# A change to a kernel

A Trainium2 kernel in Tile. Each change is traced through the code before it is run; then its result is given, and at the end why.

## The kernel

This version passes the check below.

~~~python
from contextlib import ExitStack
from itertools import zip_longest
import numpy as np
import concourse.bass as bass
import concourse.tile as tile
from concourse import mybir
from concourse.bass import ts
from concourse.masks import make_identity
from concourse._compat import with_exitstack
F32 = mybir.dt.float32
AF = mybir.ActivationFunctionType
ALU = mybir.AluOpType
AX = mybir.AxisListType
P = 128
PATCH, STRIDE = 16, 8
NF = PATCH // 2 + 1
EPS = 1e-5
TERMS = list(range(NF)) + [NF + f for f in range(1, NF - 1)]
BQ, BK, BV, DEC, G1, B1, G2, B2, MB1, EB1 = 0, 2, 4, 6, 8, 10, 12, 14, 16, 24
@with_exitstack
def vit_tower_kernel(
    ctx: ExitStack,
    tc: tile.TileContext,
    x: bass.AP,
    coef: bass.AP,
    wtok: bass.AP,
    wqkv: bass.AP,
    vecs: bass.AP,
    w1: bass.AP,
    w2: bass.AP,
    mb2: bass.AP,
    rw: bass.AP,
    ew1: bass.AP,
    ew2: bass.AP,
    eb2: bass.AP,
    out: bass.AP,
):
    nc = tc.nc
    B, C, T, V = x.shape
    D = wtok.shape[1]
    H = w1.shape[1]
    E = rw.shape[1]
    N = T // STRIDE
    KD, KH = D // P, H // P
    TT = 4
    BLK = TT * P
    NBLK = V * N // BLK
    NT = len(TERMS)
    J = STRIDE // 2
    const = ctx.enter_context(tc.tile_pool(name="const", bufs=1))
    xpool = ctx.enter_context(tc.tile_pool(name="xp", bufs=1))
    def load_x(b):
        xt = xpool.tile([P, N + 1, J * V], F32, name="xt")
        xv = x[b].rearrange("c (n h j) v -> h c n (j v)", h=2, j=J)
        nq = 4
        for q in range(nq):
            for h in range(2):
                cs = slice(q * (N // nq), (q + 1) * (N // nq))
                nc.sync.dma_start(out=xt[h * C : (h + 1) * C, cs, :], in_=xv[h, :, cs, :])
        for h in range(2):
            nc.sync.dma_start(
                out=xt[h * C : (h + 1) * C, N, :].rearrange("c (j v) -> c j v", j=J),
                in_=x[b, :, T - 1 : T, :].to_broadcast([C, J, V]),
            )
        return xt
    weff = const.tile([P, 8, D], F32)
    with tc.tile_pool(name="prep", bufs=1) as prep:
        cf = prep.tile([P, 8, NT], F32)
        nc.scalar.dma_start(out=cf, in_=coef)
        wf = prep.tile([P, NT, D], F32)
        wv = wtok.rearrange("(r c) d -> c r d", c=C)
        for h in range(2):
            rows = slice(h * C, (h + 1) * C)
            nc.scalar.dma_start(out=wf[rows, 0:NF, :], in_=wv[:, 0:NF, :])
            nc.scalar.dma_start(out=wf[rows, NF:NT, :], in_=wv[:, NF + 1 : 2 * NF - 1, :])
        xt = load_x(0)
        for m in range(8):
            nc.vector.tensor_scalar(weff[:, m, :], wf[:, 0, :], cf[:, m, 0:1], None, ALU.mult)
            for r in range(1, NT):
                nc.vector.scalar_tensor_tensor(
                    weff[:, m, :], wf[:, r, :], cf[:, m, r : r + 1], weff[:, m, :], ALU.mult, ALU.add
                )
    vec = const.tile([P, vecs.shape[1]], F32)
    nc.scalar.dma_start(out=vec, in_=vecs)
    wqkv_sb = const.tile([P, 3, KD, D], F32)
    nc.scalar.dma_start(out=wqkv_sb, in_=wqkv.rearrange("w (k p) d -> p w k d", p=P))
    w1_sb = const.tile([P, KD, H], F32)
    nc.scalar.dma_start(out=w1_sb, in_=w1.rearrange("(k p) h -> p k h", p=P))
    w2_sb = const.tile([P, KH, D], F32)
    nc.scalar.dma_start(out=w2_sb, in_=w2.rearrange("(k p) d -> p k d", p=P))
    rw_sb = const.tile([P, KD, E], F32)
    nc.scalar.dma_start(out=rw_sb, in_=rw.rearrange("(k p) e -> p k e", p=P))
    mb2_sb = const.tile([P, D], F32)
    nc.scalar.dma_start(out=mb2_sb, in_=mb2.partition_broadcast(P))
    eb2_sb = const.tile([E, D], F32)
    nc.scalar.dma_start(out=eb2_sb, in_=eb2)
    ew1_sb = const.tile([P, E, KD, D], F32)
    nc.scalar.dma_start(out=ew1_sb, in_=ew1.rearrange("e (k p) d -> p e k d", p=P))
    ew2_sb = const.tile([P, E, KD, D], F32)
    nc.scalar.dma_start(out=ew2_sb, in_=ew2.rearrange("e (k p) d -> p e k d", p=P))
    ident = const.tile([P, P], F32)
    make_identity(nc, ident)
    mhalf = const.tile([P, TT], F32)
    nc.gpsimd.memset(mhalf, -0.5)
    key0 = const.tile([P, TT, E], F32)
    for e in range(E):
        nc.gpsimd.memset(key0[:, :, e : e + 1], float(E - e))
    one = ctx.enter_context(tc.tile_pool(name="one", bufs=1))
    two = ctx.enter_context(tc.tile_pool(name="two", bufs=2))
    small = ctx.enter_context(tc.tile_pool(name="small", bufs=2))
    p_mm = ctx.enter_context(tc.tile_pool(name="p_mm", bufs=4, space=bass.MemoryType.PSUM))
    p_tm = ctx.enter_context(tc.tile_pool(name="p_tm", bufs=3, space=bass.MemoryType.PSUM))
    p_sm = ctx.enter_context(tc.tile_pool(name="p_sm", bufs=1, space=bass.MemoryType.PSUM))
    def layernorm(dst, src):
        st = small.tile([P, TT, 6], F32, name="st")
        mv = small.tile([P, TT, 2], F32, name="mv")
        for t in range(TT):
            nc.vector.bn_stats(st[:, t, :], src[:, t, :])
            nc.vector.bn_aggr(mv[:, t, :], st[:, t, :])
        rstd = small.tile([P, TT], F32, name="rstd")
        nc.gpsimd.tensor_scalar(rstd, mv[:, :, 1], EPS, None, ALU.add)
        nc.gpsimd.tensor_tensor(rstd, rstd, mhalf, ALU.pow)
        for t in range(TT):
            nc.vector.tensor_scalar(
                dst[:, t, :], src[:, t, :], mv[:, t, 0:1], rstd[:, t : t + 1], ALU.subtract, ALU.mult
            )
    def to_features(dst, src, g=None, b=None):
        for k in range(KD):
            ps = p_mm.tile([P, BLK], F32, name="mm")
            for t in range(TT):
                nc.tensor.transpose(ps[:, ts(t, P)], src[:, t, ts(k, P)], ident)
            if g is None:
                nc.scalar.copy(dst[:, k, :], ps)
            else:
                nc.scalar.activation(
                    dst[:, k, :], ps, AF.Identity, bias=vec[:, b + k : b + k + 1], scale=vec[:, g + k : g + k + 1]
                )
    def feature_mm(w, rhs, m):
        ps = p_mm.tile([P, BLK], F32, name="mm")
        for k in range(KD):
            nc.tensor.matmul(ps, lhsT=w[:, k, ts(m, P)], rhs=rhs[:, k, :], start=k == 0, stop=k == KD - 1)
        return ps
    def attention(state, xt, blk, carry):
        v0, nv = blk * BLK // N, BLK // N
        hF = one.tile([P, KD, BLK], F32, name="ret")
        for k in range(KD):
            ps = p_mm.tile([P, BLK], F32, name="mm")
            for m in range(8):
                n0, j = m // J, m % J
                nc.tensor.matmul(
                    ps,
                    lhsT=weff[:, m, ts(k, P)],
                    rhs=xt[:, n0 : n0 + N, j * V + v0 : j * V + v0 + nv],
                    start=m == 0,
                    stop=m == 7,
                )
            nc.scalar.copy(
                hF[:, k, :].rearrange("p (v n) -> p n v", n=N), ps.rearrange("p (n v) -> p n v", n=N)
            )
        yield
        h = two.tile([P, TT, D], F32, name="h")
        for t2 in range(TT // 2):
            ps = p_tm.tile([P, 2, D], F32, name="tm")
            for i in range(2):
                for k in range(KD):
                    nc.tensor.transpose(ps[:, i, ts(k, P)], hF[:, k, ts(t2 * 2 + i, P)], ident)
            nc.scalar.copy(h[:, ts(t2, 2), :], ps)
        z = one.tile([P, TT, D], F32, name="z")
        layernorm(z, h)
        zz = two.tile([P, TT, D], F32, name="zz")
        layernorm(zz, z)
        yield
        hT = one.tile([P, KD, BLK], F32, name="hT")
        to_features(hT, zz, G1, B1)
        yield
        ks = one.tile([P, KD, BLK], F32, name="ks")
        kv = one.tile([P, KD, BLK], F32, name="kv")
        mem = one.tile([P, KD, BLK], F32, name="mem")
        ret = one.tile([P, KD, BLK], F32, name="ret")
        for m in range(KD):
            at = slice(m, m + 1)
            pk = feature_mm(wqkv_sb[:, 1], hT, m)
            nc.scalar.activation(ks[:, m, :], pk, AF.Identity, bias=vec[:, BK + m : BK + m + 1])
            pv = feature_mm(wqkv_sb[:, 2], hT, m)
            nc.vector.scalar_tensor_tensor(
                kv[:, m, :], pv, vec[:, BV + m : BV + m + 1], ks[:, m, :], ALU.add, ALU.mult
            )
            nc.vector.tensor_tensor_scan(
                mem[:, m, :],
                vec[:, DEC + m : DEC + m + 1].to_broadcast([P, BLK]),
                kv[:, m, :],
                0.0 if blk == 0 else carry[:, at],
                ALU.mult,
                ALU.add,
            )
            nc.vector.tensor_copy(carry[:, at], mem[:, m, BLK - 1 : BLK])
            pq = feature_mm(wqkv_sb[:, 0], hT, m)
            nc.vector.scalar_tensor_tensor(
                ret[:, m, :], pq, vec[:, BQ + m : BQ + m + 1], mem[:, m, :], ALU.add, ALU.mult
            )
        yield
        for t2 in range(TT // 2):
            ps = p_tm.tile([P, 2, D], F32, name="tm")
            for i in range(2):
                for k in range(KD):
                    nc.tensor.transpose(ps[:, i, ts(k, P)], ret[:, k, ts(t2 * 2 + i, P)], ident)
            nc.vector.tensor_tensor(z[:, ts(t2, 2), :], ps, z[:, ts(t2, 2), :], ALU.add)
        zz = two.tile([P, TT, D], F32, name="zz")
        layernorm(zz, z)
        for t in range(TT):
            nc.gpsimd.tensor_tensor(h[:, t, :], h[:, t, :], z[:, t, :], ALU.add)
            nc.gpsimd.tensor_tensor(h[:, t, :], h[:, t, :], mb2_sb, ALU.add)
        yield
        hT = one.tile([P, KD, BLK], F32, name="hT")
        to_features(hT, zz, G2, B2)
        yield
        aT = one.tile([P, KH, BLK], F32, name="aT")
        for m in range(KH):
            ps = feature_mm(w1_sb, hT, m)
            nc.scalar.activation(aT[:, m, :], ps, AF.Relu, bias=vec[:, MB1 + m : MB1 + m + 1])
        yield
        for t2 in range(TT // 2):
            ps = p_tm.tile([P, 2, D], F32, name="tm")
            for i in range(2):
                for k in range(KH):
                    nc.tensor.matmul(
                        ps[:, i, :],
                        lhsT=aT[:, k, ts(t2 * 2 + i, P)],
                        rhs=w2_sb[:, k, :],
                        start=k == 0,
                        stop=k == KH - 1,
                    )
            nc.vector.tensor_tensor(h[:, ts(t2, 2), :], ps, h[:, ts(t2, 2), :], ALU.add)
        tok = two.tile([P, TT, D], F32, name="zz")
        layernorm(tok, h)
        nc.gpsimd.tensor_tensor(h, h, tok, ALU.add)
        yield
        tokT = two.tile([P, KD, BLK], F32, name="tokT")
        to_features(tokT, tok)
        comb = two.tile([P, TT, E], F32, name="comb")
        route(comb, tokT)
        state.update(h=h, tokT=tokT, comb=comb)
    def route(comb, tokT):
        ps = p_sm.tile([P, TT, E], F32, name="sm")
        for t in range(TT):
            for k in range(KD):
                nc.tensor.matmul(
                    ps[:, t, :], lhsT=tokT[:, k, ts(t, P)], rhs=rw_sb[:, k, :], start=k == 0, stop=k == KD - 1
                )
        shape = [P, TT, E]
        def wide(a):
            return a.unsqueeze(2).to_broadcast(shape)
        lg = small.tile(shape, F32, name="lg")
        top = small.tile([P, TT], F32, name="top")
        nc.vector.tensor_copy(lg, ps)
        nc.vector.tensor_reduce(top, lg, AX.X, ALU.max)
        nc.vector.tensor_tensor(lg, lg, wide(top), ALU.subtract)
        ex = small.tile(shape, F32, name="ex")
        nc.scalar.activation(ex, lg, AF.Exp)
        key = small.tile(shape, F32, name="key")
        oh1 = small.tile(shape, F32, name="oh1")
        nc.vector.scalar_tensor_tensor(key, lg, 0.0, key0, ALU.is_equal, ALU.mult)
        nc.vector.tensor_reduce(top, key, AX.X, ALU.max)
        nc.vector.tensor_tensor(oh1, key, wide(top), ALU.is_equal)
        nc.vector.scalar_tensor_tensor(lg, oh1, -3.0e38, lg, ALU.mult, ALU.add)
        nc.vector.tensor_reduce(top, lg, AX.X, ALU.max)
        nc.vector.tensor_tensor(key, lg, wide(top), ALU.is_equal)
        nc.vector.tensor_tensor(key, key, key0, ALU.mult)
        nc.vector.tensor_reduce(top, key, AX.X, ALU.max)
        nc.vector.tensor_tensor(key, key, wide(top), ALU.is_equal)
        nc.vector.tensor_tensor(oh1, oh1, key, ALU.add)
        nc.vector.tensor_tensor(ex, ex, oh1, ALU.mult)
        nc.vector.tensor_reduce(top, ex, AX.X, ALU.add)
        nc.vector.reciprocal(top, top)
        nc.vector.tensor_tensor(comb, ex, wide(top), ALU.mult)
    def experts(h, tokT, comb, b, blk):
        def hidden(e):
            ge = two.tile([P, KD, BLK], F32, name="ge")
            for m in range(KD):
                ps = feature_mm(ew1_sb[:, e], tokT, m)
                c = EB1 + e * KD + m
                nc.scalar.activation(ge[:, m, :], ps, AF.Gelu, bias=vec[:, c : c + 1])
            return ge
        ge = hidden(0)
        yield
        ps = p_sm.tile([E, BLK], F32, name="sm")
        for t in range(TT):
            nc.tensor.transpose(ps[:, ts(t, P)], comb[:, t, :], ident)
        combT = one.tile([E, BLK], F32, name="combT")
        nc.vector.tensor_copy(combT, ps)
        ge_next = hidden(1)
        for t2 in range(TT // 2):
            ps = p_tm.tile([P, 2, D], F32, name="tm")
            for i in range(2):
                nc.tensor.matmul(
                    ps[:, i, :], lhsT=combT[:, ts(t2 * 2 + i, P)], rhs=eb2_sb, start=True, stop=True
                )
            nc.vector.tensor_tensor(h[:, ts(t2, 2), :], ps, h[:, ts(t2, 2), :], ALU.add)
        for e in range(E):
            for t2 in range(TT // 2):
                ps = p_tm.tile([P, 2, D], F32, name="tm")
                for i in range(2):
                    for k in range(KD):
                        nc.tensor.matmul(
                            ps[:, i, :],
                            lhsT=ge[:, k, ts(t2 * 2 + i, P)],
                            rhs=ew2_sb[:, e, k, :],
                            start=k == 0,
                            stop=k == KD - 1,
                        )
                for i in range(2):
                    t = t2 * 2 + i
                    nc.vector.scalar_tensor_tensor(
                        h[:, t, :], ps[:, i, :], comb[:, t, e : e + 1], h[:, t, :], ALU.mult, ALU.add
                    )
            ge = ge_next
            if e + 2 < E:
                ge_next = hidden(e + 2)
            if e < E - 1:
                yield
        nc.sync.dma_start(out=out[b, ts(blk, BLK), :].rearrange("(t p) d -> p t d", p=P), in_=h)
    before = iter(())
    for b in range(B):
        if b:
            xt = load_x(b)
        carry = one.tile([P, KD], F32, name="carry")
        for blk in range(NBLK):
            state = {}
            for _ in zip_longest(before, attention(state, xt, blk, carry)):
                pass
            before = experts(b=b, blk=blk, **state)
    for _ in before:
        pass
def _dft():
    t = np.arange(PATCH)[:, None]
    f = np.arange(NF)[None, :]
    a = 2 * np.pi * ((t * f) % PATCH) / PATCH
    full = np.concatenate([np.cos(a), -np.sin(a)], axis=1) / np.sqrt(PATCH)
    full = full[:, TERMS].reshape(2, 2, 4, len(TERMS)).transpose(1, 0, 2, 3).reshape(2, 8, len(TERMS))
    return np.ascontiguousarray(np.repeat(full, 64, axis=0).astype(np.float32))
def kernel(**inputs):
    import concourse.bacc as bacc
    from concourse.bass_utils import run_bass_kernel_spmd
    a = {k.removeprefix("L0_"): np.asarray(v) for k, v in inputs.items()}
    def columns(v):
        return v.reshape(-1, P).T
    vecs = [
        columns(a[n])
        for n in (
            "attn_bq",
            "attn_bk",
            "attn_bv",
            "attn_decay",
            "attn_ln1_g",
            "attn_ln1_b",
            "attn_ln2_g",
            "attn_ln2_b",
            "attn_b1",
            "ffn_b1",
        )
    ]
    given = {
        "x": a["x"],
        "coef": _dft(),
        "wtok": a["tok_W"].T,
        "wqkv": np.stack([a["attn_Wq"].T, a["attn_Wk"].T, a["attn_Wv"].T]),
        "vecs": np.concatenate(vecs, axis=1),
        "w1": a["attn_W1"].T,
        "w2": a["attn_W2"].T,
        "mb2": a["attn_b2"],
        "rw": a["ffn_router_w"].T,
        "ew1": a["ffn_w1"],
        "ew2": a["ffn_w2"],
        "eb2": a["ffn_b2"],
    }
    B, C, T, V = a["x"].shape
    nc = bacc.Bacc("TRN2", target_bir_lowering=False, num_devices=1)
    arrays, args = {}, []
    for name, v in given.items():
        arrays[f"in_{name}"] = np.ascontiguousarray(v)
        args.append(nc.dram_tensor(f"in_{name}", v.shape, F32, kind="ExternalInput").ap())
    shape = (B, V * (T // STRIDE), a["tok_W"].shape[0])
    args.append(nc.dram_tensor("out_0", shape, F32, kind="ExternalOutput").ap())
    with tile.TileContext(nc) as tc:
        vit_tower_kernel(tc, *args)
    r = run_bass_kernel_spmd(nc, [arrays], core_ids=[0])
    return r.results[0]["out_0"]
~~~

## The check

Each version is built for the chip and then run in the instruction-level simulator with its race detector on. The run must end, and the outputs must be finite and agree with the reference within bounds. A version can fail by a data race, a semaphore race, a deadlock, NaN or inf, wrong values, a read of memory that it has not written, or a refusal by the build. The simulator fills memory that was never written with NaN and refuses most reads of bytes that still belong to an earlier tile. Tile gives a tile its slot at its first write; tiles of one tag take their slots in the order in which the code first writes them, while other ready work may be reordered; a deadlock over slots is found when the kernel is built.

## Change 1, to the kernel above

~~~diff
--- before.py
+++ after.py
@@ -8,6 +8,7 @@
 from concourse.masks import make_identity
 from concourse._compat import with_exitstack
 F32 = mybir.dt.float32
+I32 = mybir.dt.int32
 AF = mybir.ActivationFunctionType
 ALU = mybir.AluOpType
 AX = mybir.AxisListType
@@ -30,9 +31,8 @@
     w2: bass.AP,
     mb2: bass.AP,
     rw: bass.AP,
-    ew1: bass.AP,
-    ew2: bass.AP,
-    eb2: bass.AP,
+    wex: bass.AP,
+    route_c: bass.AP,
     out: bass.AP,
 ):
     nc = tc.nc
@@ -46,6 +46,14 @@
     BLK = TT * P
     NBLK = V * N // BLK
     NT = len(TERMS)
+    S = 2 * P
+    TOK = V * N
+    NTILE = 2 * TOK // S + E - 1
+    REG = TOK + S
+    SPARE = NTILE - 2 * TOK // S
+    ROWS = E * REG + SPARE * S
+    SMAX = TOK // S
+    NW = wex.shape[1]
     J = STRIDE // 2
     const = ctx.enter_context(tc.tile_pool(name="const", bufs=1))
     xpool = ctx.enter_context(tc.tile_pool(name="xp", bufs=1))
@@ -92,12 +100,8 @@
     nc.scalar.dma_start(out=rw_sb, in_=rw.rearrange("(k p) e -> p k e", p=P))
     mb2_sb = const.tile([P, D], F32)
     nc.scalar.dma_start(out=mb2_sb, in_=mb2.partition_broadcast(P))
-    eb2_sb = const.tile([E, D], F32)
-    nc.scalar.dma_start(out=eb2_sb, in_=eb2)
-    ew1_sb = const.tile([P, E, KD, D], F32)
-    nc.scalar.dma_start(out=ew1_sb, in_=ew1.rearrange("e (k p) d -> p e k d", p=P))
-    ew2_sb = const.tile([P, E, KD, D], F32)
-    nc.scalar.dma_start(out=ew2_sb, in_=ew2.rearrange("e (k p) d -> p e k d", p=P))
+    rc = const.tile([P, 2, P], F32)
+    nc.scalar.dma_start(out=rc, in_=route_c)
     ident = const.tile([P, P], F32)
     make_identity(nc, ident)
     mhalf = const.tile([P, TT], F32)
@@ -105,7 +109,22 @@
     key0 = const.tile([P, TT, E], F32)
     for e in range(E):
         nc.gpsimd.memset(key0[:, :, e : e + 1], float(E - e))
+    first = const.tile([P, E], F32)
+    for e in range(E):
+        nc.gpsimd.memset(first[:, e : e + 1], float(e * REG))
+    steps_f = const.tile([P, SMAX], F32)
+    for j in range(SMAX):
+        nc.gpsimd.memset(steps_f[:, j : j + 1], float(j * S))
+    zero = const.tile([P, S * D // P], F32)
+    nc.gpsimd.memset(zero, 0.0)
+    tile_f = const.tile([1, NTILE], F32)
+    for t in range(NTILE):
+        nc.gpsimd.memset(tile_f[:, t : t + 1], float(t))
+    ones_e = const.tile([P, E], F32)
+    nc.gpsimd.memset(ones_e, 1.0)
+    dram = ctx.enter_context(tc.tile_pool(name="dram", bufs=1, space=bass.MemoryType.DRAM))
     one = ctx.enter_context(tc.tile_pool(name="one", bufs=1))
+    ex3 = ctx.enter_context(tc.tile_pool(name="ex3", bufs=3))
     two = ctx.enter_context(tc.tile_pool(name="two", bufs=2))
     small = ctx.enter_context(tc.tile_pool(name="small", bufs=2))
     p_mm = ctx.enter_context(tc.tile_pool(name="p_mm", bufs=4, space=bass.MemoryType.PSUM))
@@ -140,7 +159,7 @@
         for k in range(KD):
             nc.tensor.matmul(ps, lhsT=w[:, k, ts(m, P)], rhs=rhs[:, k, :], start=k == 0, stop=k == KD - 1)
         return ps
-    def attention(state, xt, blk, carry):
+    def attention(xt, blk, carry, g):
         v0, nv = blk * BLK // N, BLK // N
         hF = one.tile([P, KD, BLK], F32, name="ret")
         for k in range(KD):
@@ -175,7 +194,6 @@
         yield
         ks = one.tile([P, KD, BLK], F32, name="ks")
         kv = one.tile([P, KD, BLK], F32, name="kv")
-        mem = one.tile([P, KD, BLK], F32, name="mem")
         ret = one.tile([P, KD, BLK], F32, name="ret")
         for m in range(KD):
             at = slice(m, m + 1)
@@ -186,17 +204,17 @@
                 kv[:, m, :], pv, vec[:, BV + m : BV + m + 1], ks[:, m, :], ALU.add, ALU.mult
             )
             nc.vector.tensor_tensor_scan(
-                mem[:, m, :],
+                ks[:, m, :],
                 vec[:, DEC + m : DEC + m + 1].to_broadcast([P, BLK]),
                 kv[:, m, :],
                 0.0 if blk == 0 else carry[:, at],
                 ALU.mult,
                 ALU.add,
             )
-            nc.vector.tensor_copy(carry[:, at], mem[:, m, BLK - 1 : BLK])
+            nc.vector.tensor_copy(carry[:, at], ks[:, m, BLK - 1 : BLK])
             pq = feature_mm(wqkv_sb[:, 0], hT, m)
             nc.vector.scalar_tensor_tensor(
-                ret[:, m, :], pq, vec[:, BQ + m : BQ + m + 1], mem[:, m, :], ALU.add, ALU.mult
+                ret[:, m, :], pq, vec[:, BQ + m : BQ + m + 1], ks[:, m, :], ALU.add, ALU.mult
             )
         yield
         for t2 in range(TT // 2):
@@ -235,12 +253,11 @@
         layernorm(tok, h)
         nc.gpsimd.tensor_tensor(h, h, tok, ALU.add)
         yield
-        tokT = two.tile([P, KD, BLK], F32, name="tokT")
+        tokT = one.tile([P, KD, BLK], F32, name="tokT")
         to_features(tokT, tok)
-        comb = two.tile([P, TT, E], F32, name="comb")
-        route(comb, tokT)
-        state.update(h=h, tokT=tokT, comb=comb)
-    def route(comb, tokT):
+        route(blk, tok, tokT, g)
+        nc.sync.dma_start(out=g["hbuf"][ts(blk, BLK), :].rearrange("(t p) d -> p t d", p=P), in_=h)
+    def route(blk, tok, tokT, g):
         ps = p_sm.tile([P, TT, E], F32, name="sm")
         for t in range(TT):
             for k in range(KD):
@@ -255,82 +272,215 @@
         nc.vector.tensor_copy(lg, ps)
         nc.vector.tensor_reduce(top, lg, AX.X, ALU.max)
         nc.vector.tensor_tensor(lg, lg, wide(top), ALU.subtract)
-        ex = small.tile(shape, F32, name="ex")
-        nc.scalar.activation(ex, lg, AF.Exp)
         key = small.tile(shape, F32, name="key")
-        oh1 = small.tile(shape, F32, name="oh1")
+        oh = small.tile([P, 2, TT, E], F32, name="oh")
         nc.vector.scalar_tensor_tensor(key, lg, 0.0, key0, ALU.is_equal, ALU.mult)
         nc.vector.tensor_reduce(top, key, AX.X, ALU.max)
-        nc.vector.tensor_tensor(oh1, key, wide(top), ALU.is_equal)
-        nc.vector.scalar_tensor_tensor(lg, oh1, -3.0e38, lg, ALU.mult, ALU.add)
-        nc.vector.tensor_reduce(top, lg, AX.X, ALU.max)
-        nc.vector.tensor_tensor(key, lg, wide(top), ALU.is_equal)
+        nc.vector.tensor_tensor(oh[:, 0], key, wide(top), ALU.is_equal)
+        nc.vector.scalar_tensor_tensor(lg, oh[:, 0], -3.0e38, lg, ALU.mult, ALU.add)
+        second = small.tile([P, TT], F32, name="second")
+        nc.vector.tensor_reduce(second, lg, AX.X, ALU.max)
+        nc.vector.tensor_tensor(key, lg, wide(second), ALU.is_equal)
         nc.vector.tensor_tensor(key, key, key0, ALU.mult)
         nc.vector.tensor_reduce(top, key, AX.X, ALU.max)
-        nc.vector.tensor_tensor(key, key, wide(top), ALU.is_equal)
-        nc.vector.tensor_tensor(oh1, oh1, key, ALU.add)
-        nc.vector.tensor_tensor(ex, ex, oh1, ALU.mult)
-        nc.vector.tensor_reduce(top, ex, AX.X, ALU.add)
-        nc.vector.reciprocal(top, top)
-        nc.vector.tensor_tensor(comb, ex, wide(top), ALU.mult)
-    def experts(h, tokT, comb, b, blk):
-        def hidden(e):
-            ge = two.tile([P, KD, BLK], F32, name="ge")
+        nc.vector.tensor_tensor(oh[:, 1], key, wide(top), ALU.is_equal)
+        ex = small.tile([P, TT], F32, name="ex")
+        nc.scalar.activation(ex, second, AF.Exp)
+        nc.vector.tensor_scalar(top, ex, 1.0, None, ALU.add)
+        cs = slice(blk * TT, (blk + 1) * TT)
+        nc.vector.reciprocal(g["cw"][:, 0, cs], top)
+        nc.vector.tensor_tensor(g["cw"][:, 1, cs], g["cw"][:, 0, cs], ex, ALU.mult)
+        both = small.tile(shape, F32, name="both")
+        nc.vector.tensor_tensor(both, oh[:, 0], oh[:, 1], ALU.add)
+        ps = p_sm.tile([P, 2, TT, E], F32, name="sm")
+        for i in range(2):
+            nc.tensor.matmul(ps[:, i], lhsT=rc[:, i, :], rhs=both, start=True, stop=True)
+        before = small.tile(shape, F32, name="before")
+        for t in range(TT):
+            prev = g["cnt"] if t == 0 else before[:, t, :]
+            nc.vector.tensor_tensor(
+                g["cnt"] if t == TT - 1 else before[:, t + 1, :], ps[:, 1, t, :], prev, ALU.add
+            ) if t else (nc.vector.tensor_copy(before[:, 0, :], prev), nc.vector.tensor_tensor(
+                before[:, 1, :], ps[:, 1, 0, :], prev, ALU.add
+            ))
+        nc.vector.tensor_tensor(before, ps[:, 0], before, ALU.add)
+        nc.vector.tensor_tensor(oh, oh, before.unsqueeze(1).to_broadcast([P, 2, TT, E]), ALU.mult)
+        nc.vector.tensor_reduce(g["rowf"][:, :, cs], oh, AX.X, ALU.add)
+        row = small.tile([P, 2, TT], I32, name="row")
+        nc.vector.tensor_copy(row, g["rowf"][:, :, cs])
+        for t in range(TT):
+            for c in range(2):
+                nc.gpsimd.indirect_dma_start(
+                    out=g["xbuf"],
+                    out_offset=bass.IndirectOffsetOnAxis(ap=row[:, c, t : t + 1], axis=0),
+                    in_=tok[:, t, :],
+                    in_offset=None,
+                )
+    def tiles_of(g):
+        n = small.tile([P, E], F32, name="n")
+        nc.vector.tensor_tensor(n, g["cnt"], first, ALU.subtract)
+        more = one.tile([P, E, SMAX], F32, name="more")
+        nc.vector.tensor_tensor(
+            more,
+            n.unsqueeze(2).to_broadcast([P, E, SMAX]),
+            steps_f.unsqueeze(1).to_broadcast([P, E, SMAX]),
+            ALU.is_gt,
+        )
+        nt = small.tile([P, E], F32, name="nt")
+        nc.vector.tensor_reduce(nt, more, AX.X, ALU.add)
+        last = small.tile([P, E], F32, name="last")
+        nc.vector.tensor_tensor_scan(last, ones_e, nt, 0.0, ALU.mult, ALU.add)
+        skip = small.tile([P, E], F32, name="skip")
+        nc.vector.tensor_scalar(skip, nt, -float(S), float(REG), ALU.mult, ALU.add)
+        shape = [1, NTILE, E]
+        past = one.tile(shape, F32, name="past")
+        nc.vector.tensor_tensor(
+            past,
+            tile_f.unsqueeze(2).to_broadcast(shape),
+            last[0:1, :].unsqueeze(1).to_broadcast(shape),
+            ALU.is_ge,
+        )
+        ef = small.tile([1, NTILE], F32, name="ef")
+        nc.vector.tensor_reduce(ef, past, AX.X, ALU.add)
+        nc.vector.tensor_tensor(past, past, skip[0:1, :].unsqueeze(1).to_broadcast(shape), ALU.mult)
+        rf = small.tile([1, NTILE], F32, name="rf")
+        nc.vector.tensor_reduce(rf, past, AX.X, ALU.add)
+        nc.vector.scalar_tensor_tensor(rf, tile_f, float(S), rf, ALU.mult, ALU.add)
+        ends = two.tile([1, E], I32, name="ends")
+        nc.vector.tensor_copy(ends, g["cnt"][0:1, :])
+        for e in range(E):
+            row = nc.sync.value_load(ends[:, e : e + 1], min_val=e * REG, max_val=e * REG + TOK)
+            nc.sync.dma_start(out=g["xbuf"][bass.ds(row, S), :].rearrange("(p c) d -> p (c d)", p=P), in_=zero)
+        table = two.tile([1, 2, NTILE], I32, name="table")
+        nc.vector.tensor_scalar(table[:, 0, :], ef, float(P), float((E - 1) * P), ALU.mult, ALU.min)
+        nc.vector.tensor_copy(table[:, 1, :], rf)
+        NR = 2 * NBLK * TT
+        shape = [P, NR, E - 1]
+        over = one.tile(shape, F32, name="over")
+        rows = g["rowf"].rearrange("p c t -> p (c t)")
+        nc.vector.tensor_tensor(
+            over,
+            rows.unsqueeze(2).to_broadcast(shape),
+            first[:, 1:].unsqueeze(1).to_broadcast(shape),
+            ALU.is_ge,
+        )
+        nc.vector.tensor_tensor(over, over, skip[:, : E - 1].unsqueeze(1).to_broadcast(shape), ALU.mult)
+        less = small.tile([P, NR], F32, name="less")
+        nc.vector.tensor_reduce(less, over, AX.X, ALU.add)
+        nc.vector.tensor_tensor(g["yrow"].rearrange("p c t -> p (c t)"), rows, less, ALU.subtract)
+        return table
+    def experts(g, b):
+        table = tiles_of(g)
+        def load(t):
+            wrow = nc.sync.value_load(table[:, 0, t : t + 1], min_val=0, max_val=(E - 1) * P)
+            row = nc.sync.value_load(table[:, 1, t : t + 1], min_val=0, max_val=ROWS - S)
+            w = ex3.tile([P, NW], F32, name="w")
+            nc.sync.dma_start(out=w, in_=wex[bass.ds(wrow, P), :])
+            xg = ex3.tile([P, 2, D], F32, name="xg")
+            nc.sync.dma_start(
+                out=xg, in_=g["xbuf"][bass.ds(row, S), :].rearrange("(c p) d -> p c d", p=P)
+            )
+            return w, xg
+        def turn(xg):
+            ps = p_mm.tile([P, KD, 2, P], F32, name="mm")
+            for k in range(KD):
+                for c in range(2):
+                    nc.tensor.transpose(ps[:, k, c, :], xg[:, c, ts(k, P)], ident)
+            xT = two.tile([P, KD, S], F32, name="xT")
+            nc.vector.tensor_copy(xT, ps.rearrange("p k c q -> p k (c q)"))
+            return xT
+        def compute(w, xT, t):
+            ge = two.tile([P, KD, S], F32, name="ge")
+            ps = p_mm.tile([P, KD, S], F32, name="mm")
             for m in range(KD):
-                ps = feature_mm(ew1_sb[:, e], tokT, m)
-                c = EB1 + e * KD + m
-                nc.scalar.activation(ge[:, m, :], ps, AF.Gelu, bias=vec[:, c : c + 1])
-            return ge
-        ge = hidden(0)
-        yield
-        ps = p_sm.tile([E, BLK], F32, name="sm")
-        for t in range(TT):
-            nc.tensor.transpose(ps[:, ts(t, P)], comb[:, t, :], ident)
-        combT = one.tile([E, BLK], F32, name="combT")
-        nc.vector.tensor_copy(combT, ps)
-        ge_next = hidden(1)
-        for t2 in range(TT // 2):
+                for k in range(KD):
+                    nc.tensor.matmul(
+                        ps[:, m, :],
+                        lhsT=w[:, k * D + m * P : k * D + (m + 1) * P],
+                        rhs=xT[:, k, :],
+                        start=k == 0,
+                        stop=k == KD - 1,
+                    )
+                nc.scalar.activation(ge[:, m, :], ps[:, m, :], AF.Gelu, bias=w[:, 5 * D + m : 5 * D + m + 1])
+            yield
             ps = p_tm.tile([P, 2, D], F32, name="tm")
-            for i in range(2):
-                nc.tensor.matmul(
-                    ps[:, i, :], lhsT=combT[:, ts(t2 * 2 + i, P)], rhs=eb2_sb, start=True, stop=True
+            for c in range(2):
+                for k in range(KD):
+                    nc.tensor.matmul(
+                        ps[:, c, :],
+                        lhsT=ge[:, k, ts(c, P)],
+                        rhs=w[:, (2 + k) * D : (3 + k) * D],
+                        start=k == 0,
+                        stop=k == KD - 1,
+                    )
+            y = two.tile([P, 2, D], F32, name="y")
+            nc.vector.tensor_tensor(y, ps, w[:, 4 * D : 5 * D].unsqueeze(1).to_broadcast([P, 2, D]), ALU.add)
+            nc.sync.dma_start(
+                out=g["ybuf"][ts(t, S), :].rearrange("(c p) d -> p c d", p=P), in_=y
+            )
+        ahead = [load(0), load(1)]
+        yield
+        w, xg = ahead.pop(0)
+        xT = turn(xg)
+        for t in range(NTILE):
+            steps = compute(w, xT, t)
+            next(steps)
+            if t + 2 < NTILE:
+                ahead.append(load(t + 2))
+            if t + 1 < NTILE:
+                w, xg = ahead.pop(0)
+                xT = turn(xg)
+            yield
+            for _ in steps:
+                pass
+        for blk in range(NBLK):
+            yield
+            h = one.tile([P, TT, D], F32, name="hc")
+            rows = ts(blk, BLK)
+            nc.sync.dma_start(out=h, in_=g["hbuf"][rows, :].rearrange("(t p) d -> p t d", p=P))
+            for t in range(TT):
+                at = blk * TT + t
+                for c in range(2):
+                    yg = small.tile([P, D], F32, name=f"yg{c}")
+                    nc.gpsimd.indirect_dma_start(
+                        out=yg,
+                        out_offset=None,
+                        in_=g["ybuf"],
+                        in_offset=bass.IndirectOffsetOnAxis(ap=g["yrow"][:, c, at : at + 1], axis=0),
+                    )
+                    nc.vector.scalar_tensor_tensor(
+                        h[:, t, :], yg, g["cw"][:, c, at : at + 1], h[:, t, :], ALU.mult, ALU.add
+                    )
+            nc.sync.dma_start(out=out[b, rows, :].rearrange("(t p) d -> p t d", p=P), in_=h)
+    with tc.manual_schedule(engines={mybir.EngineType.SP}):
+        before = iter(())
+        for b in range(B):
+            if b:
+                xt = load_x(b)
+            carry = one.tile([P, KD], F32, name="carry")
+            g = dict(
+                xbuf=dram.tile([ROWS, D], F32, name=f"xbuf{b}"),
+                ybuf=dram.tile([NTILE * S, D], F32, name=f"ybuf{b}"),
+                hbuf=dram.tile([TOK, D], F32, name=f"hbuf{b}"),
+                cw=two.tile([P, 2, NBLK * TT], F32, name="cw"),
+                rowf=two.tile([P, 2, NBLK * TT], F32, name="rowf"),
+                yrow=two.tile([P, 2, NBLK * TT], I32, name="yrow"),
+                cnt=two.tile([P, E], F32, name="cnt"),
+            )
+            nc.gpsimd.tensor_copy(g["cnt"], first)
+            for i in range(SPARE):
+                nc.sync.dma_start(
+                    out=g["xbuf"][E * REG + i * S : E * REG + (i + 1) * S, :].rearrange("(p c) d -> p (c d)", p=P),
+                    in_=zero,
                 )
-            nc.vector.tensor_tensor(h[:, ts(t2, 2), :], ps, h[:, ts(t2, 2), :], ALU.add)
-        for e in range(E):
-            for t2 in range(TT // 2):
-                ps = p_tm.tile([P, 2, D], F32, name="tm")
-                for i in range(2):
-                    for k in range(KD):
-                        nc.tensor.matmul(
-                            ps[:, i, :],
-                            lhsT=ge[:, k, ts(t2 * 2 + i, P)],
-                            rhs=ew2_sb[:, e, k, :],
-                            start=k == 0,
-                            stop=k == KD - 1,
-                        )
-                for i in range(2):
-                    t = t2 * 2 + i
-                    nc.vector.scalar_tensor_tensor(
-                        h[:, t, :], ps[:, i, :], comb[:, t, e : e + 1], h[:, t, :], ALU.mult, ALU.add
-                    )
-            ge = ge_next
-            if e + 2 < E:
-                ge_next = hidden(e + 2)
-            if e < E - 1:
-                yield
-        nc.sync.dma_start(out=out[b, ts(blk, BLK), :].rearrange("(t p) d -> p t d", p=P), in_=h)
-    before = iter(())
-    for b in range(B):
-        if b:
-            xt = load_x(b)
-        carry = one.tile([P, KD], F32, name="carry")
-        for blk in range(NBLK):
-            state = {}
-            for _ in zip_longest(before, attention(state, xt, blk, carry)):
+            for blk in range(NBLK):
+                for _ in attention(xt, blk, carry, g):
+                    next(before, None)
+            for _ in before:
                 pass
-            before = experts(b=b, blk=blk, **state)
-    for _ in before:
-        pass
+            before = experts(g, b)
+        for _ in before:
+            pass
 def _dft():
     t = np.arange(PATCH)[:, None]
     f = np.arange(NF)[None, :]
@@ -338,6 +488,11 @@
     full = np.concatenate([np.cos(a), -np.sin(a)], axis=1) / np.sqrt(PATCH)
     full = full[:, TERMS].reshape(2, 2, 4, len(TERMS)).transpose(1, 0, 2, 3).reshape(2, 8, len(TERMS))
     return np.ascontiguousarray(np.repeat(full, 64, axis=0).astype(np.float32))
+def _experts(w1, w2, b1, b2):
+    E, D, _ = w1.shape
+    parts = [w.reshape(E, -1, P, D).transpose(0, 2, 1, 3).reshape(E, P, -1) for w in (w1, w2)]
+    parts += [np.repeat(b2[:, None, :], P, axis=1), b1.reshape(E, -1, P).transpose(0, 2, 1)]
+    return np.concatenate(parts, axis=2).reshape(E * P, -1)
 def kernel(**inputs):
     import concourse.bacc as bacc
     from concourse.bass_utils import run_bass_kernel_spmd
@@ -369,9 +524,8 @@
         "w2": a["attn_W2"].T,
         "mb2": a["attn_b2"],
         "rw": a["ffn_router_w"].T,
-        "ew1": a["ffn_w1"],
-        "ew2": a["ffn_w2"],
-        "eb2": a["ffn_b2"],
+        "wex": _experts(a["ffn_w1"], a["ffn_w2"], a["ffn_b1"], a["ffn_b2"]),
+        "route_c": np.stack([np.triu(np.ones((P, P)), 1), np.ones((P, P))], axis=1).astype(np.float32),
     }
     B, C, T, V = a["x"].shape
     nc = bacc.Bacc("TRN2", target_bir_lowering=False, num_devices=1)
~~~

### Trace

1. The diff, hunk by hunk.
- `I32` is added; `ew1`, `ew2`, `eb2` give way to `wex` and `route_c`.
- New constants: `S`, `TOK`, `NTILE`, `REG`, `SPARE`, `ROWS`, `SMAX`, `NW`.
- `const` drops the expert weights and gains `rc`, `first`, `steps_f`, `zero`, `tile_f`, `ones_e`; new pools are `dram` and `ex3` (bufs 3).
- `mem` is removed and the scan writes `ks`.
- `tokT` moves to `one`; `h` is stored to `hbuf`.
- `route` computes weights `cw` and rows `rowf`, and scatters `tok` into `xbuf`.
- `tiles_of` builds `table` and `yrow`, and zeroes the tail of each region.
- `experts` loads `w` and `xg` at register offsets, writes `ybuf`, then gathers and combines.
- The driver interleaves `experts` of batch b with attention of b+1 under `tc.manual_schedule` for SP.
- Host: `_experts`, `route_c`.

2. Shapes. The offsets `BQ, BK = 0, 2` give KD = 2 and D = 256; `MB1, EB1 = 16, 24` gives KH = 8 and H = 1024. S = 256, and NW = 5·256 + 2 = 1282, which agrees with `w[:, 5 * D + m]`. SPARE = E − 1. `ps` [P, BLK] with `rhs` of N·nv columns needs N to divide 512. B, V, T and E are not printed.

3. The scan onto `ks`. `kv[:, m]` is formed from `ks[:, m]` before the scan overwrites it. The scan's inputs are `vec`, `kv` and `carry`, so the output overlaps none of them. The two later reads want the scan result and get it.

4. Weights. After the subtraction the top logit is 0 and `second` is l2 − l1. `cw[0] = 1/(1+ex)` and `cw[1] = ex/(1+ex)`, the same renormalised pair as the old `comb`.

5. Ranks. `rc[:,0,:]` is `triu(…,1)`, so out[q] sums `both[p]` over p < q: an exclusive prefix. `rc[:,1,:]` gives totals on all partitions. Each matmul has `start=True, stop=True` on disjoint columns and accumulates nothing.
- t=0: `before[0] = cnt`, `before[1] = tot0 + cnt`.
- t=1 and t=2: `before[t+1] = tot_t + before[t]`.
- t=3: `cnt = tot3 + before[3]`.
All four slices are written before `before = ps[:,0] + before`. A token's two experts differ, so rows are unique and below e·REG + TOK. `cnt` is seeded by `tensor_copy(g["cnt"], first)`. The second `sm` tile takes the single slot after `tensor_copy(lg, ps)` has read the first.

6. The table. `last` is the inclusive sum of `nt`, and `skip = REG − nt·S`. For tile t of expert e, `rf = t·S + e·REG − S·last[e−1]`, the (t − last[e−1])-th tile of region e. For a spare tile, `rf = E·REG + (t − total)·S`. Can it exceed `ROWS − S`? total ≥ 2·TOK/S, so t − total ≤ NTILE − 1 − 2·TOK/S = SPARE − 1, exactly the bound. Is NTILE enough? The ceilings sum to less than 2·TOK/S + E, so at most NTILE. `wrow` is clamped by `ALU.min` to (E−1)·P.

7. `yrow`. `less` sums `skip[e']` over e' < e, since row ≥ `first[e'+1]`. So yrow = S·last[e−1] + rank, the compact row that `ybuf[ts(t, S)]` holds. `xg` and `y` use the same `(c p)` layout. All NTILE tiles are stored, so `ybuf` is fully written before the gathers.

8. Unwritten `xbuf` rows. Region e is written by scatter on [0, n), and by the zero DMA on [n, n+S). The tiles read up to nt·S < n + S, and n + S ≤ REG keeps the zeros inside the region. The spare rows are zeroed in the driver. Every row that `load` reads has a writer; other rows are never read.

9. Ordering on `xbuf`. Scatters go out on the GpSimd queue, zero fills and loads on SP. The Trainium skill, "DMA: Bandwidth & Descriptors", states that two DMAs on one queue are not ordered and only the completion semaphore orders them. Here `xbuf` comes from `dram.tile`, so Tile records the accesses. The scatter names `out=g["xbuf"]` whole, so later readers and writers depend on it. The `bass.ds(row, S)` accesses are slices of the same tile; how widely Tile tracks a register offset is not printed. Whether `manual_schedule` alters more than SP's order is not printed either. The same page requires unique indices in one scatter, which step 5 gives.

10. Slots of `ex3`. `load(0)` and `load(1)` take two slots. At t=0, `load(2)` takes the third. At t=1, `load(3)` needs the slot of `w0`, whose last readers, the second half of `compute(0)`, are traced after the yield of trip 0 and so before `load(3)`. `compute` keeps its own `w` although the outer name is rebound. `xT` and `ge` (bufs 2): `xT(t+1)` is written after the first half of t, and `xT(t)` is then finished.

11. SP in program order: does any DMA wait on a later SP instruction? The `y(t)` store follows `load(t+2)` and depends only on earlier loads. `load_x(b+1)` needs the single `xt` slot, whose readers belong to batch b and are all traced earlier. The `hbuf` store waits on compute only. Batch b's `experts` is drained by `for _ in before` before batch b+2 seeds `cnt` or writes `cw`, `rowf` and `yrow`, so two slots suffice. `hc` is stored before its next load. No cycle appears.

12. PSUM. `turn` takes [P,2,2,128] fp32 and `compute` takes [P,2,256], 2048 bytes each, one bank. In `compute`, group m=0 ends before m=1 starts. The Trainium skill, "PSUM — Partial Sum Buffer", says the start flag clears bits and leaves data, so slice 0 survives. The Gelu read of slice 0 and the matmuls into slice 1 share a bank within one tile, which Tile serialises. Every PSUM tile is written and read between two yields. The banks stay at 4+3+1. No GpSimd or DMA operand is in PSUM.

13. Space in KiB per partition. `const` is about 34: `weff` 8, `wqkv` 6, `w1` 8, `w2` 8, `zero` 2, rest about 3. `one` is ret, z, hT, ks, kv, tokT, hc at 4 each plus `aT` 16, so 44 plus small tables. `ex3` is 3·(5128+2048) bytes, about 21. `two` is h 8, zz 8, xT, ge, y 4 each, so 28 plus small tables. `small` adds about 7. That is about 140 without `xt`, whose size is unknown. The old version held 4E KiB of expert weights, `mem`, a wider `ge` and a second slot of `tokT`; the totals are close, and the sum cannot be completed.

14. Legality. Two-input VectorE ops on [1, NTILE, E] start at partition 0 on both inputs. The I32 conversions act on exact integers far below 2^24. Each trip issues two `value_load`s on SP; in program order each is used by the next DMAs, so few registers are live. On SP the reads of `table` and `ends` finish a full batch before their slots return.

15. Weighing. No fault follows from the printed lines. The riskiest access is the `xg` load at `bass.ds(row, S)` after scatter and zero fill; it is closed by `xbuf=dram.tile(...)` being tracked and by the fill of `zero` at `ends`. The remaining risks are a build refusal over registers, space or the indirect DMA, and then a race on `xbuf`. The forecast is a pass.

Verdict before the run: it passes the check (chance of passing: 62 in 100).

### Result

The version passed the check.

## Why change 1 passed

A near version produced NaN or inf:

~~~text
NonfiniteError: xbuf0_336 has 8448 nan elements, 12.890625%
~~~

From that version to this one (the hunks that bear on the fault; 7 others are left out):

~~~diff
--- before.py
+++ after.py
@@ -50,5 +50,7 @@
     TOK = V * N
     NTILE = 2 * TOK // S + E - 1
-    ROWS = (E - 1) * TOK + max(TOK, NTILE * S)
+    REG = TOK + S
+    SPARE = NTILE - 2 * TOK // S
+    ROWS = E * REG + SPARE * S
     SMAX = TOK // S
     NW = wex.shape[1]
@@ -110,12 +112,14 @@
     first = const.tile([P, E], F32)
     for e in range(E):
-        nc.gpsimd.memset(first[:, e : e + 1], float(e * TOK))
-    steps_f = const.tile([1, E, SMAX], F32)
+        nc.gpsimd.memset(first[:, e : e + 1], float(e * REG))
+    steps_f = const.tile([P, SMAX], F32)
     for j in range(SMAX):
-        nc.gpsimd.memset(steps_f[:, :, j : j + 1], float(j * S))
-    tile_f = const.tile([1, NTILE, E - 1], F32)
+        nc.gpsimd.memset(steps_f[:, j : j + 1], float(j * S))
+    zero = const.tile([P, S * D // P], F32)
+    nc.gpsimd.memset(zero, 0.0)
+    tile_f = const.tile([1, NTILE], F32)
     for t in range(NTILE):
-        nc.gpsimd.memset(tile_f[:, t : t + 1, :], float(t))
-    ones_e = const.tile([1, E], F32)
+        nc.gpsimd.memset(tile_f[:, t : t + 1], float(t))
+    ones_e = const.tile([P, E], F32)
     nc.gpsimd.memset(ones_e, 1.0)
     dram = ctx.enter_context(tc.tile_pool(name="dram", bufs=1, space=bass.MemoryType.DRAM))
@@ -303,39 +306,67 @@
         nc.vector.tensor_tensor(before, ps[:, 0], before, ALU.add)
         nc.vector.tensor_tensor(oh, oh, before.unsqueeze(1).to_broadcast([P, 2, TT, E]), ALU.mult)
-        rowf = small.tile([P, 2, TT], F32, name="rowf")
-        nc.vector.tensor_reduce(rowf, oh, AX.X, ALU.add)
-        nc.vector.tensor_copy(g["row"][:, :, cs], rowf)
+        nc.vector.tensor_reduce(g["rowf"][:, :, cs], oh, AX.X, ALU.add)
+        row = small.tile([P, 2, TT], I32, name="row")
+        nc.vector.tensor_copy(row, g["rowf"][:, :, cs])
         for t in range(TT):
             for c in range(2):
-                at = blk * TT + t
                 nc.gpsimd.indirect_dma_start(
                     out=g["xbuf"],
-                    out_offset=bass.IndirectOffsetOnAxis(ap=g["row"][:, c, at : at + 1], axis=0),
+                    out_offset=bass.IndirectOffsetOnAxis(ap=row[:, c, t : t + 1], axis=0),
                     in_=tok[:, t, :],
                     in_offset=None,
                 )
     def tiles_of(g):
-        n = small.tile([1, E], F32, name="n")
-        nc.vector.tensor_tensor(n, g["cnt"][0:1, :], first[0:1, :], ALU.subtract)
-        more = one.tile([1, E, SMAX], F32, name="more")
-        nc.vector.tensor_tensor(more, n.unsqueeze(2).to_broadcast([1, E, SMAX]), steps_f, ALU.is_gt)
-        nt = small.tile([1, E], F32, name="nt")
+        n = small.tile([P, E], F32, name="n")
+        nc.vector.tensor_tensor(n, g["cnt"], first, ALU.subtract)
+        more = one.tile([P, E, SMAX], F32, name="more")
+        nc.vector.tensor_tensor(
+            more,
+            n.unsqueeze(2).to_broadcast([P, E, SMAX]),
+            steps_f.unsqueeze(1).to_broadcast([P, E, SMAX]),
+            ALU.is_gt,
+        )
+        nt = small.tile([P, E], F32, name="nt")
         nc.vector.tensor_reduce(nt, more, AX.X, ALU.add)
-        last = small.tile([1, E], F32, name="last")
+        last = small.tile([P, E], F32, name="last")
         nc.vector.tensor_tensor_scan(last, ones_e, nt, 0.0, ALU.mult, ALU.add)
-        skip = small.tile([1, E], F32, name="skip")
-        nc.vector.tensor_scalar(skip, nt, -float(S), float(TOK), ALU.mult, ALU.add)
-        shape = [1, NTILE, E - 1]
+        skip = small.tile([P, E], F32, name="skip")
+        nc.vector.tensor_scalar(skip, nt, -float(S), float(REG), ALU.mult, ALU.add)
+        shape = [1, NTILE, E]
         past = one.tile(shape, F32, name="past")
-        nc.vector.tensor_tensor(past, tile_f, last[:, : E - 1].unsqueeze(1).to_broadcast(shape), ALU.is_ge)
+        nc.vector.tensor_tensor(
+            past,
+            tile_f.unsqueeze(2).to_broadcast(shape),
+            last[0:1, :].unsqueeze(1).to_broadcast(shape),
+            ALU.is_ge,
+        )
         ef = small.tile([1, NTILE], F32, name="ef")
         nc.vector.tensor_reduce(ef, past, AX.X, ALU.add)
-        nc.vector.tensor_tensor(past, past, skip[:, : E - 1].unsqueeze(1).to_broadcast(shape), ALU.mult)
+        nc.vector.tensor_tensor(past, past, skip[0:1, :].unsqueeze(1).to_broadcast(shape), ALU.mult)
         rf = small.tile([1, NTILE], F32, name="rf")
         nc.vector.tensor_reduce(rf, past, AX.X, ALU.add)
-        nc.vector.scalar_tensor_tensor(rf, tile_f[:, :, 0], float(S), rf, ALU.mult, ALU.add)
+        nc.vector.scalar_tensor_tensor(rf, tile_f, float(S), rf, ALU.mult, ALU.add)
+        ends = two.tile([1, E], I32, name="ends")
+        nc.vector.tensor_copy(ends, g["cnt"][0:1, :])
+        for e in range(E):
+            row = nc.sync.value_load(ends[:, e : e + 1], min_val=e * REG, max_val=e * REG + TOK)
+            nc.sync.dma_start(out=g["xbuf"][bass.ds(row, S), :].rearrange("(p c) d -> p (c d)", p=P), in_=zero)
         table = two.tile([1, 2, NTILE], I32, name="table")
-        nc.vector.tensor_scalar(table[:, 0, :], ef, float(P), None, ALU.mult)
+        nc.vector.tensor_scalar(table[:, 0, :], ef, float(P), float((E - 1) * P), ALU.mult, ALU.min)
         nc.vector.tensor_copy(table[:, 1, :], rf)
+        NR = 2 * NBLK * TT
+        shape = [P, NR, E - 1]
+        over = one.tile(shape, F32, name="over")
+        rows = g["rowf"].rearrange("p c t -> p (c t)")
+        nc.vector.tensor_tensor(
+            over,
+            rows.unsqueeze(2).to_broadcast(shape),
+            first[:, 1:].unsqueeze(1).to_broadcast(shape),
+            ALU.is_ge,
+        )
+        nc.vector.tensor_tensor(over, over, skip[:, : E - 1].unsqueeze(1).to_broadcast(shape), ALU.mult)
+        less = small.tile([P, NR], F32, name="less")
+        nc.vector.tensor_reduce(less, over, AX.X, ALU.add)
+        nc.vector.tensor_tensor(g["yrow"].rearrange("p c t -> p (c t)"), rows, less, ALU.subtract)
         return table
     def experts(g, b):
@@ -430,11 +461,17 @@
             g = dict(
                 xbuf=dram.tile([ROWS, D], F32, name=f"xbuf{b}"),
-                ybuf=dram.tile([ROWS, D], F32, name=f"ybuf{b}"),
+                ybuf=dram.tile([NTILE * S, D], F32, name=f"ybuf{b}"),
                 hbuf=dram.tile([TOK, D], F32, name=f"hbuf{b}"),
                 cw=two.tile([P, 2, NBLK * TT], F32, name="cw"),
-                row=two.tile([P, 2, NBLK * TT], I32, name="row"),
+                rowf=two.tile([P, 2, NBLK * TT], F32, name="rowf"),
+                yrow=two.tile([P, 2, NBLK * TT], I32, name="yrow"),
                 cnt=two.tile([P, E], F32, name="cnt"),
             )
             nc.gpsimd.tensor_copy(g["cnt"], first)
+            for i in range(SPARE):
+                nc.sync.dma_start(
+                    out=g["xbuf"][E * REG + i * S : E * REG + (i + 1) * S, :].rearrange("(p c) d -> p (c d)", p=P),
+                    in_=zero,
+                )
             for blk in range(NBLK):
                 for _ in attention(xt, blk, carry, g):
~~~

The weakest place is the `xg` load from `g["xbuf"][bass.ds(row, S), :]`. It reads S = 256 whole rows, while the scatter writes only an expert's n rows. The rule comes from the check: DRAM that nothing wrote holds NaN, and the run stops on it.

The message fits one tile load: 8448 is 12.890625% of 65536 = S·D, and 8448/256 is 33 rows. The message names only `xbuf0_336`, so the reader is likely the `xg` load of an expert's last tile, with 223 rows scattered and 33 never written. The near version has no `zero` and no fill of `xbuf`.

This version closes the gap in three places. The DMA `in_=zero` at the row taken from `ends` covers [n, n+S), and the tiles end at nt·S < n + S. `REG = TOK + S`, used in `first` and `skip`, keeps that fill out of the next expert's rows. Widening `past` to E experts sends surplus tiles to `E * REG`, which the `range(SPARE)` loop zeroes; a version lacking only that loop was not run.

The fill and the load both leave from SP. The Trainium skill, "DMA: Bandwidth & Descriptors", states that a shared queue does not order them, so the order rests on Tile's tracking of the `dram.tile`. The race detector reported nothing; the chip was not run.

The trace in hindsight. Step 8 decided it: it found a writer for every row that `load` reads, the very gap the near version's message shows, and step 6 bounded the surplus tiles.

One figure is false. Step 13 says `const` is "about 34"; its own items give 8 + 6 + 8 + 8 + 2 + 3 = 35.

Step 9 rested on unprinted builder behaviour: the tracking of `bass.ds` offsets and the reach of `manual_schedule`. Step 13 lacked the size of `xt`, and "few registers are live" in step 14 was a guess about the allocator. The result settles these for the build and the simulator: space, registers and the indirect DMAs were accepted, and no race on `xbuf` was reported.

To carry over. When tokens are scattered into per-expert regions of a DRAM buffer and read back in fixed tiles of S rows, name the writer of each expert's last partial tile and of every surplus tile. Check also that the fill stays inside its own region and is ordered before the load.
